# A change to a kernel

A Trainium2 kernel in raw Bass. Each change is traced through the code before it is run; then its result is given, and at the end why.

## The inputs

From the reference program:

~~~python
kernel_name = 'mk_gnn_resnorm_d4_gnn_r16_14e615'
~~~

The reference program's inputs, by name, type and shape:

~~~text
x: float32 [3125, 128]
src: int32 [53125]
dst: int32 [53125]
edge_attr_64: float32 [53125, 64]
edge_type_4: int32 [53125]
edge_weight: float32 [53125]
node_type_3: int32 [3125]
L0_gnn_W_R: float32 [4, 256, 128]
L0_gnn_b_R: float32 [4, 128]
L0_gnn_W_Q: float32 [4, 128, 128]
L0_gnn_b_Q: float32 [4, 128]
L0_gnn_W_K: float32 [4, 128, 128]
L0_gnn_b_K: float32 [4, 128]
L0_gnn_W_V: float32 [4, 128, 128]
L0_gnn_b_V: float32 [4, 128]
L0_gnn_a_w: float32 [256, 1]
L0_gnn_a_b: float32 [1]
L1_gnn_W1: float32 [320, 128]
L1_gnn_b1: float32 [128]
L1_gnn_W2: float32 [128, 128]
L1_gnn_b2: float32 [128]
L1_gnn_Wn: float32 [128, 128]
L1_gnn_bn: float32 [128]
L1_gnn_gamma: float32 [128]
L1_gnn_beta: float32 [128]
L2_gnn_global_context: float32 [64]
L2_gnn_Wk: float32 [3, 128, 128]
L2_gnn_Wq: float32 [3, 128, 128]
L2_gnn_Wv: float32 [3, 128, 128]
L2_gnn_rel_att: float32 [8, 16, 16]
L2_gnn_rel_msg: float32 [8, 16, 16]
L2_gnn_rel_pri: float32 [8]
L2_gnn_Wa: float32 [3, 128, 128]
L2_gnn_skip: float32 [3]
L2_gnn_ln_g: float32 [128]
L2_gnn_ln_b: float32 [128]
L2_gnn_film_w: float32 [64, 256]
L2_gnn_film_b: float32 [256]
~~~

## The kernel

This version passes the check below. Parts that the changes do not touch are left out, as marked.

~~~python
from contextlib import ExitStack
import concourse.bass as bass
from concourse import mybir
from concourse.alu_op_type import AluOpType as ALU
ACT = mybir.ActivationFunctionType
AX = mybir.AxisListType
F32 = mybir.dt.float32
I32 = mybir.dt.int32
P = 128
N = 3125
D = 128
E = 53125
J = 4
GE = J * P
Q = -(-E // GE)
# ... lines 16 to 28 left out
BUCKET = 64
NB = -(-(N + 1) // BUCKET)
U = 4
KN = 5
GN = KN * P
NG = -(-N // GN)
CH = 13
NCH = Q // CH
RING = 2 * CH
NODES = NG * GN
# ... lines 39 to 44 left out
READY = [E // N * GN * (g + 1) // GE + 1 for g in range(NG - 1)] + [Q - 1]
SAFE = [E // N * GN * (g + 1) // GE - 3 for g in range(NG - 1)] + [Q - 1]
def build(nc, x, src, dst, edge_attr_64, edge_type_4, edge_weight, node_type_3,
# ... lines 48 to 72 left out
    def sb(name, shape, dt=F32):
        return top.enter_context(nc.sbuf_tensor(name, shape, dt))
# ... lines 75 to 86 left out
    through = sb("through", [H, Q + 2])
# ... lines 88 to 94 left out
    def window_bases(engines, q):
        _, bases = nc.values_load_multi_w_load_instructions(base_sb[0:1, bass.ds(q * J, J)], engines=engines, min_val=0, max_val=N,
                                                            skip_runtime_bounds_check_because="dst is a node")
        return bases
    def lay_out():
        with ExitStack() as ctx:
            def tmp(name, shape, dt=F32):
                return ctx.enter_context(nc.sbuf_tensor(name, shape, dt))
            def sem(name):
                return ctx.enter_context(nc.semaphore(name))
# ... lines 105 to 122 left out
            N_TAB = 6
            ps = [ctx.enter_context(nc.psum_tensor(f"lay_ps{i}", [P, J, Q], F32)) for i in range(N_TAB)]
# ... lines 125 to 129 left out
            with nc.Block() as block:
# ... lines 131 to 194 left out
                def _(dve):
# ... lines 196 to 255 left out
                    for g in range(NG - 1):
                        dve.tensor_scalar(late[:, g:g + 1], rows[0:1, 0, READY[g] + 1:READY[g] + 2], float(GN * (g + 1)), float(GE), ALU.is_lt, ALU.mult).then_inc(reached, 1)
# ... lines 258 to 266 left out
                    for n, to in ((2, src_t), (3, rel_idx), (5, tile_part_t)):
                        dve.wait_ge(turned, n + 1)
                        dve.tensor_copy(to[:, :].rearrange("p (q j) -> p j q", j=J), ps[n][:, :, :]).then_inc(numbers, 1)
# ... lines 270 to 272 left out
                def _(act):
                    for n, to in ((0, w_t), (1, near_t), (4, part_t)):
                        act.wait_ge(turned, n + 1)
                        act.mul(to[:, :].rearrange("p (q j) -> p j q", j=J), ps[n][:, :, :], -1.0 if n == 1 else 1.0).then_inc(copied, 1)
                @block.tensor
                def _(pe):
                    def turn(n, frm):
                        for j in range(J):
                            mm = pe.transpose(ps[n][:, j, :], frm[:, j * P:(j + 1) * P], ident[0:Q, 0:Q])
# ... lines 282 to 286 left out
                    turn(0, w_s)
                    pe.wait_ge(near, 1)
                    turn(1, near_s)
                    pe.wait_ge(keyed, 2)
                    turn(2, src_s)
                    turn(3, idx_s)
# ... lines 293 to 300 left out
                    turn(4, part_s)
                    pe.wait_ge(linked, 3)
                    turn(5, tile_part_s)
# ... lines 304 to 308 left out
    def scope(ctx, tag, slots=2):
        taken = []
        def sem(name):
            taken.append(nc.alloc_semaphore(f"{tag}_{name}"))
# ... lines 313 to 317 left out
        return (lambda name, shape, dt=F32: ctx.enter_context(nc.sbuf_tensor(f"{tag}_{name}", shape, dt)),
                lambda name, shape: ctx.enter_context(nc.psum_tensor(f"{tag}_{name}", shape, F32)),
# ... lines 320 to 356 left out
    def group_base_of(engine, q):
        return nc.values_load(base_sb[0:1, bass.ds(q * J, 1)], engines=[engine], min_val=0, max_val=N,
                              skip_runtime_bounds_check_because="dst is a node")
    def hold(eng, semaphore, count):
        if not (isinstance(count, int) and count <= 0):
            eng.wait_ge(semaphore, count)
    def node_rows(table, g):
        return table[g * GN:(g + 1) * GN, :].rearrange("(a k) f -> a (k f)", k=KN)
    def of_nodes(sums, g, k, step=1, r=0):
        first = (g * GN + k) * step + r
        return sums[:, first:first + (P - 1) * KN * step + 1:KN * step]
# ... lines 368 to 371 left out
    def rel_tables(u_cols, agg, share, parts):
        with ExitStack() as ctx:
# ... lines 374 to 395 left out
            with nc.Block() as block:
# ... lines 397 to 441 left out
                def _(pe):
                    pe.wait_ge(tables_in, 16 * 3)
                    def turn(g):
# ... lines 445 to 457 left out
                    turn(0)
                    for g in range(NG):
                        if g + 1 < NG:
                            turn(g + 1)
# ... lines 462 to 510 left out
    def rel_pass(u_cols, agg, share, parts, ends):
        with ExitStack() as ctx:
            tmp, psum, sem, pair = scope(ctx, "e0")
            GS, SLOTS, WS, KS, SS, AHEAD = 7, CH + 8, 3, 2, 3, CH + 8
# ... lines 515 to 574 left out
            def pe_program(pe, nw):
                def expand(q):
                    for w in range(nw):
                        at = nw * q + w
                        pe.wait_ge(win_in[at % WS], 16 * J * (at // WS + 1))
                        pe.wait_ge(spread_made, at + 1)
                        if w == 0:
                            hold(pe, joined, q - 2)
                        for j in range(J):
                            mm = pe.matmul(ps_r[q % 3][:, j, :], spread[:, at % SS, j * P:(j + 1) * P], window[:, at % WS, j, :],
                                           start=(w == 0 and (nw == 1 or j == 0)), stop=(w == nw - 1), skip_group_check=True)
                        mm.then_inc(expanded, 1)
                def total_up(p):
# ... lines 588 to 608 left out
                def columns(c):
                    pe.wait_ge(soft, SOFT * (c + 1))
                    hold(pe, attn_ready, c)
                    for j in range(J):
                        mm = pe.transpose(ps_b[:, j, :], ex[:, j * P:(j + 1) * P], ident[0:CROWS, 0:CROWS])
                    mm.then_inc(back_turned, 1)
                for t in range(Q + AHEAD + 1):
                    c, late = divmod(t - 3, CH)
                    if t < Q:
                        expand(t)
                    if late == 0 and 1 <= c <= NCH:
                        rows(c - 1)
                    if late == 4 and 1 <= c <= NCH:
                        columns(c - 1)
                    if 0 <= t - AHEAD < Q:
                        total_up(t - AHEAD)
            def act_program(act, nw):
# ... lines 626 to 653 left out
                def exponents(c):
                    act.wait_ge(soft, SOFT * c + 8)
                    act.activation(ex[:, :], ex[:, :], ACT.Exp, scale=-1.0).then_inc(exped, 1)
                def columns(c):
                    act.wait_ge(back_turned, c + 1)
                    hold(act, summed, nw * CH * (c - 1))
                    act.copy(attn[:, c % 2, :, :, :].rearrange("p i j r -> p j i r"),
                             ps_b[:, :, :].rearrange("p j (r i) -> p j i r", i=CH)).then_inc(attn_ready, 1)
                if nw == 1:
                    spread_out(0, 0)
                for t in range(Q + AHEAD + 1):
# ... lines 665 to 673 left out
                    if late == 2 and 1 <= c <= NCH:
                        exponents(c - 1)
                    if late == 4 and 1 <= c <= NCH:
                        columns(c - 1)
# ... lines 678 to 684 left out
            def dve_program(dve, nw):
# ... lines 686 to 697 left out
                def mark(p, w):
# ... lines 699 to 712 left out
                def add(p, w, bases):
                    at = nw * p + w
                    dve.wait_ge(summed, at + 1)
                    dve.nop(nofuse=True)
                    for j in range(J):
                        to = bass.ds(bases[j] * R + w * NEAR_KEYS, NEAR_KEYS)
                        hold(dve, added, J * at + j)
                        dve.tensor_tensor(agg[:, to], agg[:, to], ps_a[at % 2][:, j * TCOLS * R:j * TCOLS * R + NEAR_KEYS], ALU.add).then_inc(added, 1)
                    to = bass.ds(bases[0] + w * REACH, REACH)
                    hold(dve, shared, at)
                    dve.tensor_tensor(share[:, to], share[:, to], ps_a[at % 2][0:R, SHARE:SHARE + REACH], ALU.add).then_inc(shared, 1)
                    if w == 0:
                        strays = ps_a[at % 2][:, 0:SHARE].rearrange("p (j n r) -> p n r j", n=TCOLS, r=R)[:, NEAR:TCOLS, :, :]
                        dve.tensor_reduce(parts[:, 2 * p + 1:2 * p + 3, :], strays, AX.X, ALU.add).then_inc(parted, 1)
# ... lines 727 to 740 left out
                def maxima(c):
# ... lines 742 to 758 left out
                def shares(c):
# ... lines 760 to 764 left out
                def add_all(p):
                    bases = window_bases([dve.engine], p)
                    for w in range(nw):
                        if nw > 1:
                            mark(p, w)
# ... lines 770 to 773 left out
                for t in range(Q + AHEAD + 2):
                    c, late = divmod(t - 3, CH)
                    p = t - AHEAD
                    if 1 <= c <= NCH:
                        for step, work in ((0, scores), (1, maxima), (3, shares)):
                            if late == step:
                                work(c - 1)
                    if nw > 1 and 0 <= p < Q:
                        add_all(p)
                    if nw == 1 and 0 <= p < Q:
                        mark(p, 0)
# ... lines 785 to 925 left out
    def rel_nodes(agg, share, groups, h_joint):
        with ExitStack() as ctx:
# ... lines 928 to 945 left out
            with nc.Block() as block:
# ... lines 947 to 968 left out
                def _(pe):
                    def sums(g):
# ... lines 971 to 979 left out
                    def tables(g):
# ... lines 981 to 983 left out
                        for k in range(KN):
                            turn = pe.transpose(ps_x[:, k, :], x_sb[:, g, k, :], ident[:, :])
                        turn.then_inc(turned, 1)
# ... lines 987 to 994 left out
                    sums(0)
                    for g in range(NG):
                        if g + 1 < NG:
                            sums(g + 1)
# ... lines 999 to 1053 left out
    def messages(agg1, below, bucket):
        with ExitStack() as ctx:
            tmp, psum, sem, pair = scope(ctx, "e1")
            GS, WS, HS = 6, 4, 6
# ... lines 1058 to 1099 left out
            def turns(early):
                steps, at = {}, -1
                for g in range(NG):
                    at = max(READY[g] + 5 if early and g < NG - 1 else Q + 4, at + 1)
                    for part in range(KN + 8):
                        steps[at + part] = (g, part)
                    at += KN + 7
                return [(t, *steps.get(t, (None, None))) for t in range(at + 1)]
# ... lines 1108 to 1169 left out
            def pe_program(pe, nw, early):
# ... lines 1171 to 1224 left out
                def update(g, half):
                    pe.wait_ge(added, nw * (min(READY[g], Q - 1) + 1))
# ... lines 1227 to 1230 left out
                def turn(at):
# ... lines 1232 to 1245 left out
                for t, g, part in turns(early):
# ... lines 1247 to 1263 left out
                    if g is None:
# ... lines 1265 to 1267 left out
                    if 6 <= part < KN + 6:
                        turn(KN * g + part - 6)
                    if 7 <= part < KN + 7:
                        project(KN * g + part - 7)
            def act_program(act, nw, early):
# ... lines 1273 to 1314 left out
                for t, g, part in turns(early):
                    if g is not None:
# ... lines 1317 to 1338 left out
            def dve_program(dve, nw, early):
                def mark(q):
                    hold(dve, a_mm, nw * (q - (HS if nw == 1 else 1) + 1))
                    hold(dve, turned, nw * (q - HS + 1))
                    near = near_t[:, q * J:(q + 1) * J].unsqueeze(2).to_broadcast([P, J, REACH])
                    for w in range(1, nw):
                        dve.tensor_tensor(hot[:, w - 1, :, :], steps_down[:, w * REACH:(w + 1) * REACH].unsqueeze(1).to_broadcast([P, J, REACH]), near, ALU.is_equal)
                    dve.tensor_tensor(mixed[:, q % HS, :, 0:REACH], steps_down[:, 0:REACH].unsqueeze(1).to_broadcast([P, J, REACH]), near, ALU.is_equal).then_inc(marked, 1)
# ... lines 1347 to 1350 left out
                def add(q):
                    base = group_base_of(dve.engine, q)
                    for w in range(nw):
                        at = nw * q + w
                        to = bass.ds(base + w * REACH, REACH)
                        dve.wait_ge(a_mm, at + 1)
                        hold(dve, added, at)
                        dve.tensor_tensor(agg1[:, to], agg1[:, to], ps_a[:, :], ALU.add).then_inc(added, 1)
# ... lines 1359 to 1418 left out
                if nw == 1:
                    mark(0)
                    mark(1)
                for t, g, part in turns(early):
                    if nw == 1:
                        if t + 2 < Q:
                            mark(t + 2)
# ... lines 1426 to 1429 left out
                    elif t < Q:
                        mark(t)
# ... lines 1432 to 1442 left out
                    if g is None:
# ... lines 1444 to 1466 left out
    def head_and_rows(agg2, parts, below, bucket, first_bucket, bucket_base):
        with ExitStack() as ctx:
            tmp, psum, sem, pair = scope(ctx, "e2")
            ROWS = CH * H
            RING, WS = 24, 3
# ... lines 1472 to 1478 stand in the diff
            spread = tmp("spread", [P, 2, GE])
            minus_lane = tmp("minus_lane", [P, P // WIN])
# ... lines 1481 to 1501 left out
            y, u = tmp("y", [P, KN, D]), tmp("u", [P, KN, D])
            stats, mean_var = tmp("stats", [P, KN, 6]), tmp("mean_var", [P, KN, 2])
# ... lines 1504 to 1510 stand in the diff
            rank, row = tmp("rank", [P, 2, TU]), tmp("row", [P, RS, TU], I32)
            starts, ahead = tmp("starts", [P, 2, NB]), tmp("ahead", [P, PIECE, NB])
# ... lines 1513 to 1525 left out
            ps_k = ps_c[:, 0:NB * TU].rearrange("p (b t) -> p b t", t=TU)
# ... lines 1527 to 1533 left out
            win_in, offsets_in, src_in, sent = pair("win_in", WS), pair("offsets_in", WS), pair("src_in", RING), pair("sent", RING)
            own_stored = pair("own_stored", NG)
            prepared, bucketed, scanned, carried, counted, chosen, ranked, placed, tagged, starts_mm, starts_out, based = (sem(n) for n in
                ("prepared", "bucketed", "scanned", "carried", "counted", "chosen", "ranked", "placed", "tagged", "starts_mm", "starts_out", "based"))
            SAID, BASES = 4, 4 * (Q // PIECE)
# ... lines 1539 to 1550 left out
            SOFT, JOIN, N_WEIGHTS, SET_UP = 9, 16, 8, 4
            n_pre = 1 + NT + NT + 2 + NT
            wide_b = lambda a: a[:, :].unsqueeze(1).to_broadcast([P, KN, D])
# ... lines 1554 to 1571 stand in the diff
                row_group = t - first_row(early)
# ... lines 1573 to 1582 stand in the diff
                if before < Q:
                    eng.wait_ge(weighed, before + 1)
                else:
                    eng.wait_ge(sent[v % RING], 16 * J * len(range(Q + (v - Q) % RING, v, RING)))
            def softening(t, lag):
                return SOFT_AT.index(t - lag) if t - lag in SOFT_AT else None
            def pool_program(pool):
                for q in range(Q):
                    hold(pool, weighed, q - RING + 1)
                    pool.nop(nofuse=True)
                    for j in range(J):
                        pool.indirect_dma_start(kv[:, q % RING, j, :], None, kv_table,
                                                bass.IndirectOffsetOnAxis(ap=src_idx[:, q * J + j:q * J + j + 1], axis=0)).then_inc(src_in[q % RING], 16)
                far_spread(pool, lambda nw, gw, early: send_rows(pool, early))
            def send_rows(pool, early):
                number = numbers(early)
                for q in range(Q):
                    slot = (Q + q) % RING
                    pool.wait_ge(taken, number[True, q] + 1)
# ... lines 1602 to 1604 left out
                    for j in range(J):
                        pool.indirect_dma_start(in_order, bass.IndirectOffsetOnAxis(ap=row[:, q // 2 % RS, q % 2 * J + j:q % 2 * J + j + 1], axis=0),
                                                kv[:, slot, j, 0:D + 1], None).then_inc(sent[slot], 16)
                for slot in range(RING):
                    pool.wait_ge(sent[slot], 16 * J * len([q for q in range(Q) if (Q + q) % RING == slot]))
            def sync_program(sp, nw, gw, early):
                def links(c):
                    hold(sp, soft, SOFT * c)
                    for to, frm in ((pen_c, pen_row), (same_c, same_row)):
                        for h in range(H):
                            sp.dma_start(to[h * CH:h * CH + SIZES[c], :], frm[AT[c]:AT[c + 1], :]).then_inc(links_in, 16)
                number = numbers(early)
                def load(rows, q):
                    n = number[rows, q]
# ... lines 1619 to 1638 left out
                    sp.dma_start(types[:, :, :], type_pad[0:NG * GN].rearrange("(g p k) -> p g k", p=P, k=KN)).then_inc(weights_in, 16)
                def store(g):
                    sp.wait_ge(normed2, g + 1)
# ... lines 1642 to 1648 stand in the diff
                    for rows, q in expansions(t, early):
                        load(rows, q)
# ... lines 1651 to 1656 left out
                    for c in range(1, PARTS):
                        if t == AT[c] + min(SIZES[c] - 1, 9):
# ... lines 1659 to 1661 left out
            def pe_program(pe, nw, gw, early):
                number = numbers(early)
                def expand(n):
                    for w in range(nw):
                        at = nw * n + w
                        pe.wait_ge(win_in[at % WS], 16 * (at // WS + 1))
                        pe.wait_ge(spread_made, at + 1)
                        if w == 0:
                            hold(pe, taken, n - 1)
                        for j in range(J):
                            mm = pe.matmul(ps_q[n % 2][:, j, :], spread[0:gw, at % 2, j * P:(j + 1) * P], window[0:gw, at % WS, :],
                                           start=(w == 0 and (nw == 1 or j == 0)), stop=(w == nw - 1), skip_group_check=True)
                        mm.then_inc(expanded, 1)
                def count(u):
                    s = u % 2
                    flat = lambda a: a.rearrange("p b t -> p (b t)")
                    pe.wait_ge(attn_ready, PARTS - 1 if early and u < SAID else PARTS)
                    pe.wait_ge(prepared, 3)
                    pe.wait_ge(carried, u + 1)
# ... lines 1681 to 1692 stand in the diff
                    for w in range(nw):
                        at = nw * p + w
# ... lines 1695 to 1710 left out
                                mm = pe.matmul(to[:, gw:gw + 2], weighted[:, p % 2, j, :], onehot[:, p % 2, j, REACH:REACH + 2], start=(j == 0), stop=(j == J - 1))
                        mm.then_inc(summed, 1)
# ... lines 1713 to 1718 stand in the diff
                        mm = pe.transpose(ps_s[:, j, :], a_now[:, c % 2, j, :], ident[:, :])
                    mm.then_inc(rows_turned, 1)
                def columns(c):
                    pe.wait_ge(soft, SOFT * (c + 1))
                    for j in range(J):
                        mm = pe.transpose(ps_b[:, j, :], ex[:, j * P:(j + 1) * P], ident[0:ROWS, 0:ROWS])
                    mm.then_inc(back_turned, 1)
# ... lines 1726 to 1731 left out
                def turn_parts(g, chunks):
                    W = min(READY[g] + 1, Q) if early else Q
# ... lines 1734 to 1743 left out
                def join(g):
                    W = min(READY[g] + 1, Q) if early else Q
                    pe.wait_ge(step, JOIN * (g + 1))
                    pe.wait_ge(at_nodes, g + 1)
# ... lines 1748 to 1790 stand in the diff
                    act.wait_ge(set_up, SET_UP)
                    act.wait_ge(offsets_in[n % WS], 16 * (n // WS + 1))
# ... lines 1793 to 1798 left out
                def mark(p):
                    hold(act, summed, nw * (p - 1))
                    for j in range(J):
                        far = act.activation(onehot[:, p % 2, j, :], marks[:, :], ACT.Abs, bias=part_t[:, p * J + j:p * J + j + 1], scale=-1.0)
                    far.then_inc(apart_made, 1)
                    act.wait_ge(apart_made, p + 1)
                    act.activation(onehot[:, p % 2, :, :], onehot[:, p % 2, :, :], ACT.Relu, bias=1.0, scale=-1.0).then_inc(marked, 1)
                def tag(q):
                    slot_free(act, Q + q)
                    act.copy(kv[:, (Q + q) % RING, :, D:D + 1], src_t[:, q * J:(q + 1) * J].unsqueeze(2)).then_inc(tagged, 1)
                def exponents(c):
                    act.wait_ge(soft, SOFT * c + 3)
                    act.activation(ex[:, :], ex[:, :], ACT.Exp).then_inc(exped, 1)
                def columns(c):
                    act.wait_ge(back_turned, c + 1)
                    hold(act, weighed, AT[max(c - 1, 0)])
                    act.copy(attn[:, c % 2, :, :].rearrange("p i (j h) -> p j i h", h=H),
                             ps_b[:, :, :].rearrange("p j (h i) -> p j i h", h=H)).then_inc(attn_ready, 1)
                def join_exponents(g):
                    W = min(READY[g] + 1, Q) if early else Q
# ... lines 1819 to 1828 left out
                if nw == 1:
                    spread_out(0)
# ... lines 1831 to 1846 stand in the diff
                        if t + 1 in totals:
                            mark(totals[t + 1])
                    else:
                        for p in ps:
# ... lines 1851 to 1856 stand in the diff
            def dve_program(dve, nw, gw, early):
                number = numbers(early)
                def weigh_row(q):
                    n = number[True, q]
                    dve.wait_ge(expanded, nw * (n + 1))
                    slot_free(dve, Q + q)
                    dve.tensor_tensor(kv[:, (Q + q) % RING, :, 0:D], ps_q[n % 2][:, :, :],
                                      w_t[:, q * J:(q + 1) * J].unsqueeze(2).to_broadcast([P, J, D]), ALU.mult).then_inc(taken, 1)
                def mark(u):
                    s = u % 2
                    hold(dve, counted, u - 1)
                    hold(dve, chosen, u - 1)
                    dve.tensor_tensor(inside[:, s, :, :], iota[:, 0:NB].unsqueeze(2).to_broadcast([P, NB, TU]),
                                      bucket[:, u * TU:(u + 1) * TU].unsqueeze(1).to_broadcast([P, NB, TU]), ALU.is_equal).then_inc(bucketed, 1)
                    dve.wait_ge(bucketed, u + 1)
                    hold(dve, carried, u)
                    dve.tensor_tensor_scan(tally[:, s, :, :].rearrange("p b t -> p (b t)"), renew[:, :, :].rearrange("p b t -> p (b t)"),
                                           inside[:, s, :, :].rearrange("p b t -> p (b t)"), 0.0, ALU.mult, ALU.add).then_inc(scanned, 1)
                    dve.wait_ge(scanned, u + 1)
                    dve.wait_ge(carried, u + 1)
                    dve.tensor_tensor(carry[:, (u + 1) % 2, :], carry[:, s, :], tally[:, s, :, TU - 1], ALU.add).then_inc(carried, 1)
                def place(u):
                    dve.wait_ge(counted, u + 1)
                    hold(dve, ranked, u)
                    dve.tensor_tensor(picked[:, :, :], ps_k, inside[:, u % 2, :, :], ALU.mult).then_inc(chosen, 1)
                    dve.wait_ge(chosen, u + 1)
# ... lines 1883 to 1891 stand in the diff
                    at = 2 * b
                    hold(dve, based, at)
                    if b == 0:
                        dve.wait_ge(pads_stored, 16 * 4)
                    dve.tensor_tensor(ahead[:, :, :], starts[:, side, :].unsqueeze(1).to_broadcast([P, PIECE, NB]),
                                      iota[:, n * PIECE:(n + 1) * PIECE].unsqueeze(2).to_broadcast([P, PIECE, NB]), ALU.is_le).then_inc(based, 1)
                    dve.wait_ge(based, at + 1)
                    dve.tensor_reduce((last if side else first)[:, n * PIECE:(n + 1) * PIECE], ahead[:, :, :], AX.X, ALU.add).then_inc(based, 1)
                def bases():
                    dve.wait_ge(based, BASES)
                    dve.tensor_tensor(last[:, :], last[:, :], first[:, :], ALU.subtract).then_inc(based, 1)
                    for g in range(NG - 1):
                        dve.tensor_scalar(late_at[:, g:g + 1], first[0:1, READY[g] + 1:READY[g] + 2], float(GN // BUCKET * (g + 1) + 1), float(GE),
# ... lines 1905 to 1913 left out
                def score(q):
                    c, i = chunk_of[q]
                    n = number[False, q]
                    dve.wait_ge(expanded, nw * (n + 1))
                    dve.wait_ge(src_in[q % RING], 16 * J * (q // RING + 1))
                    hold(dve, reduced, q)
                    dve.tensor_tensor(kv[:, q % RING, :, 0:D], kv[:, q % RING, :, 0:D], ps_q[n % 2][:, :, :], ALU.mult).then_inc(taken, 1)
                    dve.wait_ge(taken, n + 1)
                    hold(dve, rows_turned, c - 1)
                    dve.tensor_reduce(a_now[:, c % 2, :, i:(H - 1) * CH + i + 1:CH], kv[:, q % RING, :, 0:D].rearrange("p j (h o) -> p j h o", o=DH), AX.X, ALU.add).then_inc(reduced, 1)
                def weigh(p):
                    c, i = chunk_of[p]
                    dve.wait_ge(attn_ready, c + 1)
                    hold(dve, summed, nw * (p - 1))
                    dve.tensor_tensor(weighted[:, p % 2, :, :].rearrange("p j (h o) -> p j h o", o=DH),
                                      kv[:, p % RING, :, D:2 * D].rearrange("p j (h o) -> p j h o", o=DH),
                                      attn[:, c % 2, i, :].rearrange("p (j h) -> p j h", h=H).unsqueeze(3).to_broadcast([P, J, H, DH]),
                                      ALU.mult).then_inc(weighed, 1)
# ... lines 1932 to 1945 left out
                def maxima(c):
# ... lines 1947 to 1958 left out
                def sums(c):
# ... lines 1960 to 1966 left out
                def shares(c):
# ... lines 1968 to 1974 left out
                def take_ends(c):
                    dve.wait_ge(ends_mm, c + 1)
                    dve.tensor_copy(ends[:, :, AT[c]:AT[c + 1]], ps_e[:, :, 0:SIZES[c]]).then_inc(ends_out, 1)
# ... lines 1978 to 1994 left out
                def join_maxima(g):
                    at = JOIN * g
                    W = min(READY[g] + 1, Q) if early else Q
                    W2 = 2 * W
                    dve.wait_ge(ends_out, chunk_of[W - 1][0] + 1)
# ... lines 2000 to 2012 left out
                def join_shares(g):
                    at = JOIN * g
                    W = min(READY[g] + 1, Q) if early else Q
# ... lines 2016 to 2034 left out
                def join_parts(g):
                    at = JOIN * g
                    W = min(READY[g] + 1, Q) if early else Q
# ... lines 2038 to 2045 left out
                def join_add(g):
                    dve.wait_ge(added, nw * (min(READY[g] + 1, Q) if early else Q))
# ... lines 2048 to 2051 left out
                def own_part(g):
                    hold(dve, again, g)
                    dve.tensor_tensor(u[:, :, :], x_sb[:, g, :, :], wide_b(own), ALU.mult).then_inc(own_made, 1)
                    dve.wait_ge(own_made, 2 * g + 1)
                    dve.tensor_tensor(u[:, :, :], u[:, :, :], wide_b(shift), ALU.add).then_inc(own_made, 1)
                    hold(dve, normed2, g)
# ... lines 2058 to 2071 stand in the diff
                    dve.wait_ge(aggr, g + 1)
                    for k in range(KN):
# ... lines 2074 to 2128 left out
                dve.tensor_tensor(head_of[:, :], mine_of[:, :], below_of[:, :], ALU.mult).then_inc(set_up, 1)
                dve.tensor_reduce(place_of[:, :], matches, AX.X, ALU.add).then_inc(set_up, 1)
                dve.wait_ge(set_up, SET_UP)
# ... lines 2132 to 2168 stand in the diff
                    if t == 3:
                        set_links()
# ... lines 2171 to 2174 left out
                    if t == 9:
# ... lines 2176 to 2178 left out
                        dve.wait_ge(prepared, 2)
                        dve.memset(renew[:, :, 0:1], 0.0).then_inc(prepared, 1)
# ... lines 2181 to 2199 stand in the diff
                    pool_program(pool)
                @block.sync
# ... lines 2202 to 2212 left out
    def last_nodes(first_bucket, bucket_base):
        with ExitStack() as ctx:
            tmp, psum, sem, pair = scope(ctx, "n3")
            RS, HS, SIDE = 3, 4, 2 * BUCKET
            PER = 4
            rows = tmp("rows", [P, RS, PER, J, D + 1])
            apart, onehot = tmp("apart", [P, 2, PER, J]), tmp("onehot", [P, HS, J, SIDE])
            distance = tmp("distance", [P, J, SIDE])
            sums = tmp("sums", [P, NODES + GE])
# ... lines 2222 to 2226 left out
            rows_in = pair("rows_in", RS)
# ... lines 2228 to 2232 left out
            def turns(early):
                steps, at = {}, -1
                for g in range(NG):
                    at = max(READY[g] + 3 if early and g < NG - 1 else Q + 2, at + 1)
                    for part in range(4):
                        steps[at + part] = (g, part)
                    at += 3
                return [(t, *steps.get(t, (None, None))) for t in range(at + 1)]
# ... lines 2241 to 2244 left out
            def sync_program(sp, nw, early):
                def load(c):
                    hold(sp, summed, nw * PER * (c - RS + 1))
                    sp.dma_start(rows[:, c % RS, :, :, :].rearrange("p g j f -> p g (j f)"),
                                 in_order[c * PER * GE:(c + 1) * PER * GE, :].rearrange("(g p j) f -> p g (j f)", p=P, j=J)).then_inc(rows_in[c % RS], 16)
# ... lines 2250 to 2255 left out
                for t, g, part in turns(early):
                    if part == 3:
                        late[t + RS * PER] = g
# ... lines 2259 to 2266 left out
            def pe_program(pe, nw, early):
                def total_up(q):
                    for w in range(nw):
                        at = nw * q + w
                        by_v, by_s = marks_of(q, nw)
                        if by_scalar(q, nw):
                            pe.wait_ge(marked_a, by_s + 1)
                        else:
                            pe.wait_ge(marked, by_v + w + 1)
                        hold(pe, added, at - 1)
                        for j in range(J):
                            mm = pe.matmul(ps_a[at % 2][:, :], rows[:, q // PER % RS, q % PER, j, 0:D], onehot[:, at % HS, j, :], start=(j == 0), stop=(j == J - 1))
                        mm.then_inc(summed, 1)
                def update(g):
                    pe.wait_ge(added, nw * (min(READY[g], Q - 1) + 1))
                    hold(pe, mixed, g - 1)
                    for k in range(KN):
                        mm = pe.matmul(ps_n[g % 2][:, k, :], of_nodes(sums, g, k), ident[:, :], start=True, stop=True)
                    mm.then_inc(n_mm, 1)
                for t, g, part in turns(early):
                    if t < Q:
                        total_up(t)
                    if part == 0:
                        update(g)
            def act_program(act, nw, early):
                def mark(q):
                    by_s = marks_of(q, nw)[1]
                    c = q // PER
                    act.wait_ge(shifted, c + 1)
                    hold(act, marked_a, by_s)
                    for j in range(J):
                        far = act.activation(distance[:, j, :], iota[:, 0:SIDE], ACT.Abs, bias=apart[:, c % 2, q % PER, j:j + 1], scale=-1.0)
                    far.then_inc(distant, 1)
                    hold(act, summed, q - HS + 1)
                    act.wait_ge(distant, by_s + 1)
                    act.activation(onehot[:, q % HS, :, :], distance[:, :, :], ACT.Relu, bias=1.0, scale=-1.0).then_inc(marked_a, 1)
# ... lines 2303 to 2309 left out
                for t, g, part in turns(early):
# ... lines 2311 to 2314 left out
                    if t < Q and by_scalar(t, nw):
                        mark(t)
            def dve_program(dve, nw, early):
                def shift(c):
                    dve.wait_ge(rows_in[c % RS], 16 * (c // RS + 1))
                    hold(dve, summed, nw * PER * (c - 1))
                    dve.tensor_tensor(apart[:, c % 2, :, :], rows[:, c % RS, :, :, D],
                                      first_bucket[:, c * PER:(c + 1) * PER].unsqueeze(2).to_broadcast([P, PER, J]), ALU.subtract).then_inc(shifted, 1)
                def mark(q, w):
                    at = nw * q + w
                    c = q // PER
                    dve.wait_ge(shifted, c + 1)
                    hold(dve, summed, at - HS + 1)
                    dve.tensor_tensor(onehot[:, at % HS, :, :], iota[:, 0:SIDE].unsqueeze(1).to_broadcast([P, J, SIDE]),
                                      apart[:, c % 2, q % PER, :].unsqueeze(2).to_broadcast([P, J, SIDE]), ALU.is_equal).then_inc(marked, 1)
                def add(q, w, base):
                    at = nw * q + w
                    to = bass.ds(base + w * SIDE, SIDE)
                    dve.wait_ge(summed, at + 1)
                    hold(dve, added, at)
                    dve.tensor_tensor(sums[:, to], sums[:, to], ps_a[at % 2][:, :], ALU.add).then_inc(added, 1)
                def base_of(q):
                    return nc.values_load(bucket_base[0:1, q:q + 1], engines=[dve.engine], min_val=0, max_val=(NB - 1) * BUCKET,
                                          skip_runtime_bounds_check_because="src is a node")
# ... lines 2339 to 2355 left out
                dve.memset(sums[:, :], 0.0).then_inc(cleared, 1)
                dve.wait_ge(cleared, 1)
                if nw == 1:
                    shift(0)
                    mark(0, 0)
                    mark(1, 0)
                for t, g, part in turns(early):
                    if nw > 1 and t < Q:
# ... lines 2364 to 2366 left out
                        for w in range(nw):
# ... lines 2368 to 2371 left out
                            mark(t, w)
                            add(t, w, base)
                    if nw == 1 and t + 2 < Q:
                        if (t + 2) % PER == 0:
                            shift((t + 2) // PER)
                        if not by_scalar(t + 2, nw):
                            mark(t + 2, 0)
# ... lines 2379 to 2437 left out
~~~

## The check

Each version is built for the chip and then run in the instruction-level simulator with its race detector on. The run must end, and the outputs must be finite and agree with the reference within bounds. A version can fail by a data race, a semaphore race, a deadlock, NaN or inf, wrong values, a read of memory that it has not written, or a refusal by the build. The simulator fills memory that was never written with NaN and refuses most reads of bytes that still belong to an earlier tile.

## Change 1, to the kernel above

~~~diff
--- before.py
+++ after.py
@@ -1472,7 +1472,8 @@
             SIZES = [CH] * NCH
             PARTS = len(SIZES)
             AT = [sum(SIZES[:c]) for c in range(PARTS + 1)]
-            SOFT_AT = [AT[c + 1] + 1 for c in range(PARTS)]
+            SOFT_AT = [AT[c + 1] for c in range(PARTS)]
+            NODE_STEPS = 17
             chunk_of = [(c, i) for c in range(PARTS) for i in range(SIZES[c])]
             kv = tmp("kv", [P, RING, J, 2 * D])
             offsets, window = tmp("offsets", [P, WS, GE]), tmp("window", [P, WS, D])
@@ -1504,7 +1505,7 @@
             var_eps, root, inverse = (tmp(n, [P, KN]) for n in ("var_eps", "root", "inverse"))
             stats2, mean_var2 = tmp("stats2", [P, KN, 6]), tmp("mean_var2", [P, KN, 2])
             var_eps2, root2, inverse2 = (tmp(n, [P, KN]) for n in ("var_eps2", "root2", "inverse2"))
-            TU, RS, PIECE = 2 * J, 4, 4
+            TU, RS, PIECE = 2 * J, 6, 4
             minus_after, renew = tmp("minus_after", [P, P]), tmp("renew", [P, NB, TU])
             inside, tally = tmp("inside", [P, 2, NB, TU]), tmp("tally", [P, 2, NB, TU])
             carry, picked = tmp("carry", [P, 2, NB]), tmp("picked", [P, NB, TU])
@@ -1554,18 +1555,17 @@
             flat = lambda a: a.rearrange("h q n -> h (q n)")
             total_at = []
             for p in range(Q):
-                total_at.append(max(SOFT_AT[chunk_of[p][0]] + 4, total_at[-1] + 1 if total_at else 0))
+                total_at.append(max(SOFT_AT[chunk_of[p][0]] + 5, total_at[-1] + 1 if total_at else 0))
             totals = dict(zip(total_at, range(Q)))
             def first_row(early):
-                return Q - 2 if early else total_at[Q - 1] + 2 + 7 * NG
+                return Q - 2 if early else total_at[Q - 1] + 2 + NODE_STEPS * NG
             def turns(early):
                 steps, at = {}, -1
                 for g in range(NG):
-                    at = max(total_at[READY[g] if early else Q - 1] + 2, SOFT_AT[PARTS - 1] + 4 if early and g == NG - 2 else 0, at + 1)
-                    stride = 2 if early else 1
-                    for part in range(7):
-                        steps[at + stride * part] = (g, part)
-                    at += stride * 6
+                    at = max(total_at[READY[g] if early else Q - 1] + 2, at + 1)
+                    for part in range(NODE_STEPS):
+                        steps[at + part] = (g, part)
+                    at += NODE_STEPS - 1
                 end = max(at, first_row(early) + Q + 1)
                 return [(t, [totals[t]] if t in totals else [], *steps.get(t, (None, None))) for t in range(end + 1)]
             def expansions(t, early):
@@ -1573,10 +1573,13 @@
                 return ([(False, t)] if 0 <= t < Q else []) + ([(True, row_group)] if 0 <= row_group < Q else [])
             def numbers(early):
                 return {which: n for n, which in enumerate(x for t in range(first_row(early) + Q) for x in expansions(t, early))}
+            counts = {Q - 5 + turn: turn for turn in range(SAID)}
+            for turn in range(SAID, Q // 2):
+                counts[max(SOFT_AT[PARTS - 1] + 5 + turn - SAID, first_row(True) + 2 * turn - 6)] = turn
             def count_of(t, early):
                 s0 = first_row(early)
-                if early and t < s0 + 2 * SAID:
-                    return t - (Q - 4) if 0 <= t - (Q - 4) < SAID else None
+                if early:
+                    return counts.get(t)
                 return (t - s0) // 2 if t >= s0 and (t - s0) % 2 == 0 and (t - s0) // 2 < Q // 2 else None
             def slot_free(eng, v):
                 before = v - RING
@@ -1642,7 +1645,7 @@
                     sp.dma_start(node_rows(x_last, g), x_sb[:, g, :, :].rearrange("p k f -> p (k f)")).then_inc(own_stored[g], 16)
                 late = {}
                 for t, ps, g, part in turns(early):
-                    if part == 6:
+                    if part == NODE_STEPS - 1:
                         late[t + (6 if early else 1)] = g
                     if t in late:
                         store(late.pop(t))
@@ -1681,12 +1684,10 @@
                     pe.wait_ge(scanned, u + 1)
                     pe.wait_ge(bucketed, u + 1)
                     hold(pe, chosen, u)
-                    hold(pe, starts_out, 1 if u > 5 else 0)
                     pe.matmul(flat(ps_k), minus_after[:, :], flat(inside[:, s, :, :]), start=True, stop=False)
                     pe.matmul(flat(ps_k), ones[:, :], flat(tally[:, s, :, :]), start=False, stop=False)
                     pe.matmul(ps_k, ones[:, :], carry[:, s, :].unsqueeze(2).to_broadcast([P, NB, TU]), start=False, stop=True).then_inc(counted, 1)
                 def bucket_starts():
-                    pe.wait_ge(chosen, 6)
                     pe.matmul(ps_c[:, 0:NB], ones[:, :], below[:, :], start=True, stop=True).then_inc(starts_mm, 1)
                 def total_up(p):
                     pe.wait_ge(weighed, p + 1)
@@ -1713,6 +1714,7 @@
                 def rows(c):
                     pe.wait_ge(reduced, AT[c + 1])
                     hold(pe, attn_ready, c)
+                    pe.wait_ge(starts_out, 1)
                     if early and c == PARTS - 1:
                         pe.wait_ge(chosen, SAID)
                     for j in range(J):
@@ -1748,43 +1750,43 @@
                     hold(pe, blended, NT * KN * g)
                     for n in range(2):
                         pe.matmul(ps_n[n][:, 0:GN // 2], joint[0:W, :], at_node[0:W, n * (GN // 2):(n + 1) * (GN // 2)], start=True, stop=True).then_inc(joint_mm, 1)
-                def products(g):
+                def products(g, a):
                     pe.wait_ge(joined, 2 * (g + 1))
-                    for k in range(KN):
+                    for k in range(a, min(a + 2, KN)):
                         hold(pe, blended, NT * (KN * g + k - 1))
                         pe.matmul(ps_n[k % 2][:, 0:NT * D], of_nodes(agg2, g, k), wa[:, :, :].rearrange("f t c -> f (t c)"), start=True, stop=True).then_inc(h_mm, 1)
                 blocks = 0
                 chunks = 0
                 for t, ps, g, part in turns(early):
+                    for which in expansions(t, early):
+                        expand(number[which])
+                    for p in ps:
+                        total_up(p)
                     c = softening(t, 0)
                     if c is not None:
                         rows(c)
-                    c = softening(t, 3)
+                    c = softening(t, 4)
                     if c is not None:
                         columns(c)
                         lay_ends(c, blocks)
                         chunks = c + 1
-                    for which in expansions(t, early):
-                        expand(number[which])
-                    for p in ps:
-                        total_up(p)
                     turn = count_of(t, early)
                     if turn is not None:
                         count(turn)
-                    if t == first_row(early) + 11:
+                    if t == 10:
                         bucket_starts()
                     if t == 8:
                         pe.wait_ge(weights_in, 16 * N_WEIGHTS)
                         pe.wait_ge(pre, 1)
                         pe.matmul(ps_n[0][:, 0:2 * D], context_all, film_w, start=True, stop=True).then_inc(film_mm, 1)
                         pe.wait_ge(pre, n_pre + 4)
-                    if part == 2:
+                    if part == 3:
                         turn_parts(g, chunks)
                         blocks = g + 1
-                    if part == 3:
+                    if part == 5:
                         join(g)
-                    if part == 4:
-                        products(g)
+                    if part in (7, 9, 11):
+                        products(g, part - 7)
             def act_program(act, nw, gw, early):
                 number = numbers(early)
                 def spread_out(n):
@@ -1831,16 +1833,10 @@
                 for t, ps, g, part in turns(early):
                     if part == 1:
                         join_exponents(g)
-                    if part == 5:
+                    if part == 13:
                         first_root(g)
-                    if part == 6:
+                    if part == 15:
                         second_root(g)
-                    c = softening(t, 1)
-                    if c is not None:
-                        exponents(c)
-                    c = softening(t, 3)
-                    if c is not None:
-                        columns(c)
                     for which in expansions(t + 1 if nw == 1 else t, early):
                         spread_out(number[which])
                     if nw == 1:
@@ -1851,6 +1847,12 @@
                             mark(p)
                     if 0 <= t - first_row(early) < Q:
                         tag(t - first_row(early))
+                    c = softening(t, 1)
+                    if c is not None:
+                        exponents(c)
+                    c = softening(t, 4)
+                    if c is not None:
+                        columns(c)
                     if t == 6:
                         act.wait_ge(weights_in, 16 * N_WEIGHTS)
                         act.activation(alpha[:, :], skip[:, :], ACT.Sigmoid).then_inc(sig, 1)
@@ -1883,9 +1885,8 @@
                     hold(dve, placed, u - 1)
                     dve.tensor_reduce(rank[:, u % 2, :], picked[:, :, :].rearrange("p b t -> p t b"), AX.X, ALU.add).then_inc(ranked, 1)
                     dve.wait_ge(ranked, u + 1)
-                    for q in (2 * (u - RS), 2 * (u - RS) + 1):
-                        if q >= 0:
-                            dve.wait_ge(sent[(Q + q) % RING], 16 * J * (q // RING + 1))
+                    for q in range(max(2 * (u - RS), 0), 2 * (u - RS) + 2):
+                        dve.wait_ge(sent[(Q + q) % RING], 16 * J * (q // RING + 1))
                     dve.tensor_copy(row[:, u % RS, :], rank[:, u % 2, :]).then_inc(placed, 1)
                 def base_piece(b):
                     n, side = divmod(b, 2)
@@ -2058,14 +2059,16 @@
                     for k in range(KN):
                         kp = dve.tensor_scalar(y[:, k, :], x_sb[:, g, k, :], keep[:, g * KN + k:g * KN + k + 1], None, ALU.mult)
                     kp.then_inc(kept, 1)
-                def blend(g):
+                def blend(g, a):
                     dve.wait_ge(kept, g + 1)
-                    for k in range(KN):
+                    for k in range(a, min(a + 2, KN)):
                         dve.wait_ge(h_mm, KN * g + k + 1)
                         for n in range(NT):
                             hold(dve, blended, NT * (KN * g + k) + n)
                             dve.scalar_tensor_tensor(out=y[:, k, :], in0=ps_n[k % 2][:, n * D:(n + 1) * D], scalar=mask[:, n, g * KN + k:g * KN + k + 1],
                                                      in1=y[:, k, :], op0=ALU.mult, op1=ALU.add).then_inc(blended, 1)
+                    if a + 2 < KN:
+                        return
                     dve.wait_ge(blended, NT * KN * (g + 1))
                     stats_of(dve, y[:, :, :], stats[:, :, :], mean_var[:, :, :], var_eps[:, :], stat, aggr, eps, g + 1)
                 def norm(g):
@@ -2132,37 +2135,31 @@
                 dve.wait_ge(cleared, 3)
                 waiting = []
                 for t, ps, g, part in turns(early):
-                    for p in waiting:
-                        add(p)
-                    waiting = []
+                    for p in ps:
+                        weigh(p)
                     for rows, q in expansions(t - 1 if nw == 1 else t, early):
                         (weigh_row if rows else score)(q)
-                    turn = count_of(t - 1, early)
+                    for p in waiting if nw == 1 else ps:
+                        add(p)
+                    waiting = ps
+                    turn = count_of(t, early)
                     if turn is not None:
-                        place(turn)
-                    if t == first_row(early) + 12:
+                        mark(turn)
+                    if t == 11:
                         dve.wait_ge(starts_mm, 1)
                         for way in range(2):
                             out_to = dve.tensor_scalar(starts[:, way, :], ps_c[:, 0:NB], float(-way * (GE - 1)), 1.0 / GE, ALU.add, ALU.mult)
                         out_to.then_inc(starts_out, 1)
                         dve.wait_ge(starts_out, 1)
-                    turn = count_of(t, early)
-                    if turn is not None:
-                        mark(turn)
-                    if 0 <= t - first_row(early) - 14 < 2 * (Q // PIECE):
-                        base_piece(t - first_row(early) - 14)
-                    if t == first_row(early) + 14 + 2 * (Q // PIECE):
+                    piece = t - first_row(early) - 44
+                    if 0 <= piece < 2 * (Q // PIECE):
+                        base_piece(piece)
+                    if piece == 2 * (Q // PIECE):
                         bases()
-                    for p in ps:
-                        weigh(p)
-                        if nw > 1:
-                            add(p)
-                        else:
-                            waiting.append(p)
-                    c = softening(t, 3)
+                    c = softening(t, 5)
                     if c is not None:
                         take_ends(c)
-                    for lag, work in ((0, maxima), (1, sums), (2, shares)):
+                    for lag, work in ((1, maxima), (2, sums), (3, shares)):
                         c = softening(t, lag)
                         if c is not None:
                             work(c)
@@ -2181,19 +2178,22 @@
                         dve.wait_ge(prepared, 3)
                     if part == 0:
                         join_maxima(g)
-                    if part == 1:
+                    if part == 2:
                         join_shares(g)
-                    if part == 2:
+                    if part == 4:
                         join_parts(g)
-                    if part == 3:
+                    if part == 6:
                         join_add(g)
                         own_part(g)
-                    if part == 4:
-                        blend(g)
-                    if part == 5:
+                    if part in (8, 10, 12):
+                        blend(g, part - 8)
+                    if part == 14:
                         norm(g)
-                    if part == 6:
+                    if part == 16:
                         norm_again(g)
+                    turn = count_of(t - 1, early)
+                    if turn is not None:
+                        place(turn)
             with nc.Block() as block:
                 @block.gpsimd
                 def _(pool):
~~~

### Trace

1. The hunks in order.
   - `SOFT_AT` drops by 1; `NODE_STEPS = 17`.
   - `row` has `RS` 6 instead of 4.
   - `total_at` uses +5; `first_row`, `turns`, `counts` and `count_of` change.
   - The sync store keys on part 16.
   - `count` loses its `starts_out` wait; `bucket_starts` loses its `chosen` wait; `rows` gains `starts_out`.
   - `products` and `blend` take a start `a`.
   - The PE, ACT and DVE loops are reordered. `ps_c`, `ps_s`, `ps_b`, `ps_e` and `ps_n` are among the PSUM tensors concerned.
   - `place` has a new range for its `sent` waits.

2. Numbers. Q=104, NG=5, PARTS=8, and READY is 22, 43, 64, 86, 103. SOFT_AT is now 13, 26, ..., 104. total_at[0] is 13+5=18, and p=13 gives max(31, 31), so total_at[p]=p+18 and the last is 121, as before. Early node turns are g0 42..58, g1 63..79, g2 84..100, g3 106..122, g4 123..139. `first_row` is 102 early and 123+85=208 otherwise. The late form has nodes 123..207. The ends are 207 and 313.

3. Does softmax still close in time? PE `rows(0)` at t=13 waits `reduced` 13. DVE does `score(12)` at t=13, which needs expand(12) from t=12. Lags are then maxima 1, exponents 1, sums 2, shares 3, columns 4, take_ends 5. `weigh(13)` at t=31 waits `attn_ready` 2, made by ACT at t=26+4=30. ACT `columns(c)` holds `weighed, AT[c-1]`; for c=7 that is 78, reached at t=95, against t=108. No engine waits on a later step of another.

4. `kv` slots. `weigh_row(q)` comes at t=103+q (nw=1). `slot_free` wants weighed 81+q, made at t=98+q. For q≥24 the wait is on `sent`, and those sends depend on `placed`. The gather of q waits for weigh(q-24), at t=q-6, before score at t=q+1. Weighing before scoring inside one t touches different slots, since q-p is 17 (nw=1) or 18, below 24.

5. `counts`: turns 0..3 at t=99..102. Later turns are at max(105+u, 96+2u): 4→109, 5→110, 9→114, 10→116, 51→198. Keys are distinct, and all 52 turns occur. `place(u)` follows at t+1, the last at 199. In the late form the last count is at 310 and its place at 311.

6. Can consecutive turns deadlock? At t DVE runs `mark(u)`, then `place(u-1)` at the end. `mark(u)` holds `counted` and `chosen` at u-1, made by turn u-2. PE `count(u)` waits bucketed, scanned and carried from `mark(u)`, and `chosen` u from `place(u-1)`, which needs count(u-1) at t-1. DVE work between mark and place needs PE results from t-1 or earlier: take_ends after lay_ends, join_parts (4) after turn_parts (3), blend (8) after products (7). `norm` at part 14 needs ACT part 13. No cycle forms.

7. The `row` ring. `place(u)` waits on rows 2u-12 and 2u-11 before overwriting `row[:, u % 6]`, whose previous user was turn u-6. For u=6 the range is 0..1; for u<6 it is empty, since the stop is at most 0. For u=6 the value is 16·4·1, and for q=24 it is 16·4·2. Place(6) is at t=112 and rows 0, 1 are weighed at 103, 104. For them Pool needs `place(0)`, present by t=100. The pool side also uses `% RS`. Growth is 64 bytes per partition.

8. `bucket_starts` at t=10. It writes `ps_c[:, 0:NB]` and increments `starts_mm`. DVE at t=11 waits for it, reads both ways and increments `starts_out` once. Could `rows(0)` overwrite an unread bank? `pe.wait_ge(starts_out, 1)` now stands ahead of the transposes, and t=11 precedes t=13 on DVE. Counts come after `rows(0)` on the same queue. `below` is an argument made in an earlier block. `ones` is not among the printed temporaries; the line that fills it is left out. If it were one of the `prepared` buffers, the removed wait would matter, but the printed `prepared` steps concern `renew` and the declaration beside it is `minus_after`.

9. `ps_s` and `ps_b` against `ps_k`. Turns 0..3 wait `attn_ready` 7, from ACT t=95. `rows(7)` at t=104 waits `chosen` 4, from place(3) at DVE t=103. Turn 4 waits `attn_ready` 8, made at t=108. The removal of `hold(starts_out...)` in `count` is covered by `rows`. Does `take_ends(7)` at t=109, now behind `mark(4)`, meet count(4) in a shared bank? Declarations of `ps_e` are left out. `lay_ends(c, blocks)` and `turn_parts(g, chunks)` carry counters against each other, which points to those two sharing space; `rows` shows no wait for ends. Nothing printed places `ps_e` in the bank of `ps_c`, though this order did change.

10. The dropped floor for g=3. `lay_ends(7, 3)` is at PE t=108, `turn_parts(3, 8)` at 109. If it waits for ends_out 8, DVE gives that at t=109 after `mark(4)`, needing nothing from PE past t=108. join_maxima(3) at 106 wants ends_out 7, given at t=96. For g=4 it wants 8, given at 109 against 123.

11. `products` and `blend`. Starts 0, 2, 4 give k = 0,1 | 2,3 | 4. `hold(blended, NT*(KN*g+k-1))` frees the `ps_n` buffer of k-2: k=2 in part 9 follows blend part 8. `blend` returns early at a=0 and a=2 and runs the statistics at a=4. The join of the next group holds NT·KN·g. ACT roots at 13 and 15 sit between DVE 12, 14 and 16.

12. Base pieces run t=146..197, bases at 198; late form 252..303 and 304. Both lie inside the loops, and `based` reaches 104. Stores: 139+6=145 and 207+1=208 occur too. The wait for the stores needs only earlier DVE steps.

13. Expansion order. PE now expands before `rows`. At t=102 two groups are expanded; ACT `spread_out` for t+1 needs at most the expansions of t, which PE does first. For nw>1 DVE weighs, scores, then adds, while PE expands and totals; of PE's totals `weigh` needs only `summed` of p-2.

14. Weighing. The riskiest new access is the early `bucket_starts` write into `ps_c`, closed by `starts_out` ahead of `rows`. What remains is the bank of `ps_e` against count(4) and the fill of `ones`, both on unprinted lines. The forecast is that the version should pass.

Verdict before the run: it passes the check (chance of passing: 77 in 100).

### Result

The version failed with a data race.

~~~text
RaceCondition: Single-core race (core 0)
WRITE(e2_carry) without proper synchronization with prior op READ(e2_carry) which is PE instruction #4424, but this WRITE is only synchronized with PE instructions through #4421.
Prior Instruction I-170464 :  PE Matmult out=[dt.float32@e2_ps_c_set:[[512, 128], [1, 392]]] in=[dt.float32@e2_carry_set:[[98, 128], [1, 49], [0, 8]], dt.float32@ones_set:[[128, 128], [1, 128]]] start_tensor_calc=False stop_tensor_calc=True tile_size=(128, 128) tile_position=(0, 0)  update:S[e2_counted]++1
Current Instruction I-190878 : DVE TensorTensor wait:S[e2_carried]>=2 out=[dt.float32@e2_carry_set:[[98, 128], [1, 49]]] in=[dt.float32@e2_carry_set+49:[[98, 128], [1, 49]], dt.float32@e2_tally_set+399:[[784, 128], [8, 49]]] op=AluOpType.add  update:S[e2_carried]++1
~~~

## Trying a fix

The DVE write to `e2_carry` waits for `carried` 2, so it is the carry add of `mark(1)`, into half 0. The earlier read, PE #4424, updates `counted`: it is the last matmul of `count(0)`, on half 0. In general `mark(u)` overwrites half (u+1)%2, which `count(u-1)` reads. `mark` only holds `counted` at u-1, proving `count(u-2)`. Formerly `place(u-1)`, with its wait for `counted` u, preceded `mark(u)`. Moving `place` to the end of the DVE step, while `counts` puts turns 0 to 3 and 4 to 9 one step apart, removed that cover. Step 6 listed the holds without the carry. A wait for `counted` u must precede the add; placed just there, it keeps the new order and does not hold back the comparison and scan.

~~~diff
--- before.py
+++ after.py
@@ -1877,4 +1877,5 @@
                     dve.wait_ge(scanned, u + 1)
                     dve.wait_ge(carried, u + 1)
+                    hold(dve, counted, u)
                     dve.tensor_tensor(carry[:, (u + 1) % 2, :], carry[:, s, :], tally[:, s, :, TU - 1], ALU.add).then_inc(carried, 1)
                 def place(u):
~~~

The new wait orders each carry write after the last matmul that reads its half. It cannot close a cycle: `count(u-1)` needs `mark(u-1)` and `place(u-2)`, both earlier on DVE, and its PE step needs nothing later from DVE. `inside` and `tally` have readers two turns back, which the existing holds cover. No memory is added. The remaining risk is a fault hidden behind this one, likely in unprinted node or PSUM lines under the new order. Chance of passing: 83 in 100.

The patched version passed the check.

The run confirms that the added wait closes the race and that no second fault showed in the check; the patched version was not run on a chip. The patch cures the fault and keeps all of the change. It gives up the overlap of `mark(u)`'s carry add with `count(u-1)` in consecutive turns; at wider spacing `place(u-1)` has already waited for that count. The printed lines show no other place to mend.

## Why change 1 failed

The deciding rule, which the Trainium skill's architecture overview states, is that engines run independently and are ordered only through semaphores. A result on a chip could be wrong: if PE lags, `count(u-1)` reads a later running count and ranks come out wrong (not run).

The trace in hindsight. Step 6 went wrong. It used the hold at u-1 only to rule out a deadlock, and did not ask which wait had protected each buffer before `place` moved behind `mark`. The buffers were not taken one at a time: `inside` and `tally` are rewritten in slot `u % 2`, but `carry` is written in the other slot. Trying u=1 against `count(0)` would have shown it.

The same step says that `count(u)` waits for `carried` from `mark(u)`. `mark(u)` itself waits for u+1 before its own increment, so `count(u)` needs only the earlier one.

Step 14 named `ps_c` as the riskiest access, and the moved `place` never appeared among the risks. The turn times in steps 2, 5 and 12 recount correctly.

To carry over. When a call is moved later on its engine's queue, list the waits inside it and check each buffer that the calls it used to precede write against its earlier readers and writers, and each buffer that they read against its earlier writers. A two-slot buffer written at `(u + 1) % 2` and read at `u % 2` needs the reader of turn u-1 finished, one turn later than its neighbours at `u % 2`.
